# A change to a kernel

A Trainium2 kernel in Tile for eight cores. Each change is traced through the code before it is run; then its result is given, and at the end why.

## The inputs

From the reference program:

~~~python
kernel_name = 'mk_prb_d1_jaxref_r2_1632b0'
~~~

The reference program's inputs, by name, type and shape, before any split over the cores:

~~~text
L0_attn_x: bfloat16 [8, 1024, 512]
L0_attn_wq: bfloat16 [512, 16, 32]
L0_attn_wk: bfloat16 [512, 16, 32]
L0_attn_wv: bfloat16 [512, 16, 32]
L0_attn_wo: bfloat16 [512, 512]
L0_attn_omega: bfloat16 [128, 32]
L0_attn_ln1_g: bfloat16 [512]
L0_attn_ln1_b: bfloat16 [512]
L0_attn_w1: bfloat16 [512, 2048]
L0_attn_b1: bfloat16 [2048]
L0_attn_w2: bfloat16 [2048, 512]
L0_attn_b2: bfloat16 [512]
L0_attn_ln2_g: bfloat16 [512]
L0_attn_ln2_b: bfloat16 [512]
L0_ffn_W_r: bfloat16 [512, 512]
L0_ffn_W_k: bfloat16 [512, 512]
L0_ffn_W_v: bfloat16 [512, 512]
L0_ffn_mu_r: bfloat16 [512]
L0_ffn_mu_k: bfloat16 [512]
~~~

## The kernel

This version passes the check below.

~~~python
import math
import numpy as np
import ml_dtypes
from concourse import bass, mybir
from concourse.kernels.custom_comms.mesh import tile_mesh_allgather_device
BF = mybir.dt.bfloat16
F32 = mybir.dt.float32
ACT = mybir.ActivationFunctionType
ALU = mybir.AluOpType
AX = mybir.AxisListType
S, D, H, K, M, FF = 1024, 512, 16, 32, 128, 2048
NT = S // 128
NC4 = D // 128
KA = K + 1
def input_shard_spec():
    return {"L0_attn_x": (("core_a", "core_b", "hbm"), None, None)}
def _consts():
    p = np.arange(128)
    ident = np.eye(128)
    sel = np.zeros((128, 4, 128))
    for c in range(4):
        sel[(p % 16) == 4 * c + p // 32, c, :] = 1.0
    return np.concatenate([ident, sel.reshape(128, 512)], axis=1).astype(ml_dtypes.bfloat16)
def kernel(tc, ins, outs):
    nc = tc.nc
    out = outs[0]
    ins = {k: v[tuple(slice(None) for _ in v.shape)] for k, v in ins.items()}
    x = ins["L0_attn_x"]
    cst_d = nc.inline_tensor(_consts(), name="cst_tbl")
    sc = float(K) ** -0.25
    epsq = 1e-6 * math.sqrt(M)
    with (
        tc.tile_pool(name="w", bufs=1) as wp,
        tc.tile_pool(name="a", bufs=1) as ap_,
        tc.tile_pool(name="t", bufs=3) as tp,
        tc.tile_pool(name="sm", bufs=4) as sp,
        tc.tile_pool(name="ps", bufs=5, space=bass.MemoryType.PSUM) as ps,
        tc.tile_pool(name="pk", bufs=1, space=bass.MemoryType.PSUM) as pk,
        tc.tile_pool(name="pt", bufs=2, space=bass.MemoryType.PSUM) as pt,
        tc.tile_pool(name="dr", bufs=1, space=bass.MemoryType.DRAM) as dr,
    ):
        def mm(cols=512):
            return ps.tile([128, cols], F32, name="mm", tag="mm")
        x_sb = ap_.tile([128, NT, D], BF, name="x_sb")
        xr_ = x[0].rearrange("(i p) d -> p i d", p=128)
        cst = wp.tile([128, 640], BF, name="cst")
        nc.sync.dma_start(out=x_sb[:, 0:2], in_=xr_[:, 0:2])
        nc.scalar.dma_start(out=x_sb[:, 2:4], in_=xr_[:, 2:4])
        nc.sync.dma_start(out=x_sb[:, 4:6], in_=xr_[:, 4:6])
        nc.scalar.dma_start(out=x_sb[:, 6:8], in_=xr_[:, 6:8])
        nc.sync.dma_start(out=cst[:], in_=cst_d[:, :])
        ident = cst[:, 0:128]
        sel = cst[:, 128:640].rearrange("p (c m) -> p c m", c=4)
        def wload(name, ap, eng, a):
            t = wp.tile([128, a, ap.shape[-1]], BF, name=name)
            eng.dma_start(out=t[:], in_=ap.rearrange("(a p) n -> p a n", p=128))
            return t
        f2 = lambda a: a.rearrange("d h k -> d (h k)")
        om_l = wp.tile([128, 4, K], BF, name="om_l")
        nc.sync.dma_start(out=om_l[:], in_=ins["L0_attn_omega"].unsqueeze(1).to_broadcast([128, 4, K]))
        vec = wp.tile([32, 128], BF, name="vec")
        wqkv = wp.tile([128, 3, 4, D], BF, name="wqkv", tag="wA")
        wk, wv, wq = wqkv[:, 0], wqkv[:, 1], wqkv[:, 2]
        for t_, nm, eng in ((wk, "wk", nc.scalar), (wv, "wv", nc.sync), (wq, "wq", nc.scalar)):
            eng.dma_start(out=t_, in_=f2(ins["L0_attn_" + nm]).rearrange("(a p) n -> p a n", p=128))
        raw = tp.tile([128, 3, 4, D], BF, name="raw", tag="big", bufs=2)
        wk_r, wr_r, wv_r = raw[:, 0], raw[:, 1], raw[:, 2]
        for t_, nm, eng in ((wk_r, "W_k", nc.sync), (wr_r, "W_r", nc.scalar), (wv_r, "W_v", nc.sync)):
            eng.dma_start(out=t_, in_=ins["L0_ffn_" + nm].rearrange("(a p) n -> p a n", p=128))
        o = 0
        for nm in ("L0_ffn_mu_r", "L0_ffn_mu_k", "L0_attn_ln1_g", "L0_attn_ln1_b", "L0_attn_b1"):
            a = ins[nm]
            n = a.shape[0] // 128
            nc.sync.dma_start(out=vec[o:o + n, :], in_=a.rearrange("(a p) -> a p", p=128))
            o += n
        wo = wload("wo", ins["L0_attn_wo"], nc.scalar, 4)
        g2b = wp.tile([128, D], BF, name="g2b")
        lb2b = wp.tile([128, D], BF, name="lb2b")
        b2r = wp.tile([128, D], BF, name="b2r")
        nc.gpsimd.memset(b2r[:], 0.0)
        nc.sync.dma_start(out=g2b[:], in_=ins["L0_attn_ln2_g"].partition_broadcast(128))
        nc.sync.dma_start(out=lb2b[:], in_=ins["L0_attn_ln2_b"].partition_broadcast(128))
        nc.sync.dma_start(out=b2r[0:1, :], in_=ins["L0_attn_b2"].unsqueeze(0))
        w1 = wload("w1", ins["L0_attn_w1"], nc.sync, 4)
        mh = wp.tile([128, NT], F32, name="mh")
        nc.gpsimd.memset(mh[:], -0.5)
        epsw = wp.tile([128, 128], BF, name="epsw")
        nc.gpsimd.memset(epsw[:], epsq)
        ones1 = wp.tile([128, 128], BF, name="ones1")
        nc.gpsimd.memset(ones1[:], 1.0)
        bones = wp.tile([128, 4], BF, name="bones")
        nc.gpsimd.memset(bones[:], 0.0)
        for j in range(4):
            nc.gpsimd.memset(bones[32 * j:32 * j + 32, j:j + 1], 1.0)
        omB = wp.tile([128, 4, 128], BF, name="omB")
        nc.gpsimd.memset(omB[:], 0.0)
        omT = wp.tile([128, 128], BF, name="omT")
        tr = pt.tile([128, 8, 128], BF, name="tr", tag="tr")
        nc.tensor.transpose(tr[:, 0], om_l[:].rearrange("p a k -> p (a k)"), ident)
        nc.vector.tensor_copy(omT[:], tr[:, 0])
        for j in range(4):
            nc.vector.tensor_copy(omB[32 * j:32 * j + 32, j, :], omT[32 * j:32 * j + 32, :])
        vecT = wp.tile([128, 32], F32, name="vecT")
        tr = pt.tile([128, 8, 128], BF, name="tr", tag="tr")
        nc.tensor.transpose(tr[:, 0, 0:32], vec[:], ident[0:32, 0:32])
        nc.vector.tensor_copy(vecT[:], tr[:, 0, 0:32])
        muR, muK, g1, b1c, bff = (vecT[:, 0:4], vecT[:, 4:8], vecT[:, 8:12], vecT[:, 12:16], vecT[:, 16:32])
        def rstd_of(mv, n, eps):
            ve = sp.tile([128, n], F32, name="ve", tag=f"ve{n}")
            nc.vector.tensor_scalar(ve[:], mv[:, :, 1], eps, None, ALU.add)
            rs = sp.tile([128, n], F32, name="rs", tag=f"rs{n}")
            nc.gpsimd.tensor_tensor(rs[:], ve[:], mh[:, 0:n], ALU.pow)
            return rs
        xn = ap_.tile([128, NT, D], BF, name="xn")
        xnT = ap_.tile([128, NC4, S], BF, name="xnT")
        for q in range(4):
            mv = sp.tile([128, 2, 2], F32, name="mv", tag="mv2")
            for u in range(2):
                st = sp.tile([128, 6], F32, name="st", tag="st")
                nc.vector.bn_stats(st[:], x_sb[:, 2 * q + u])
                nc.vector.bn_aggr(mv[:, u], st[:])
            rs = rstd_of(mv, 2, 1e-5)
            for u in range(2):
                i = 2 * q + u
                nc.vector.tensor_scalar(xn[:, i], x_sb[:, i], mv[:, u, 0:1], rs[:, u:u + 1], ALU.subtract, ALU.mult)
            tr = pt.tile([128, 4, 2, 128], BF, name="tr", tag="tr")
            for u in range(2):
                for c in range(4):
                    nc.tensor.transpose(tr[:, c, u], xn[:, 2 * q + u, 128 * c:128 * c + 128], ident)
            nc.vector.tensor_copy(xnT[:, :, 256 * q:256 * q + 256], tr[:].rearrange("p c u t -> p c (u t)"))
        def proj_T(w, c, dst, pool_sq):
            for hf in range(2):
                p = mm()
                for kk in range(4):
                    nc.tensor.matmul(p[:], w[:, kk, 128 * c:128 * c + 128], xnT[:, kk, 512 * hf:512 * hf + 512],
                                     start=kk == 0, stop=kk == 3)
                nc.scalar.activation(dst[:, 512 * hf:512 * hf + 512], p[:], ACT.Copy, scale=sc)
            nc.gpsimd.tensor_tensor(pool_sq, dst, dst, ALU.mult)
        def kq_tiles(c):
            kT = tp.tile([128, S], BF, name="kT", tag="kT", bufs=2)
            kS = tp.tile([128, S], BF, name="kS", tag="kS", bufs=2)
            proj_T(wk, c, kT[:], kS[:])
            return kT, kS
        qT = ap_.tile([128, 4, S], BF, name="qT")
        qsq = ap_.tile([128, NT, 4, 4], F32, name="qsq")
        vA = ap_.tile([128, NT, H, KA], BF, name="vA")
        nc.gpsimd.memset(vA[:, :, :, K:KA], 1.0)
        kq = [kq_tiles(0)]
        for i in range(NT):
            p = mm()
            for kk in range(4):
                nc.tensor.matmul(p[:], xnT[:, kk, 128 * i:128 * i + 128], wv[:, kk], start=kk == 0, stop=kk == 3)
            nc.scalar.copy(vA[:, i, :, 0:K], p[:].rearrange("p (h k) -> p h k", k=K))
        kv = ap_.tile([128, H, KA], BF, name="kv")
        for c in range(4):
            if c < 3:
                kq.append(kq_tiles(c + 1))
            kT, kS = kq[c]
            sq = pk.tile([128, NT, 4], F32, name="sq", tag="sq")
            for i in range(NT):
                nc.tensor.matmul(sq[:, i], kS[:, 128 * i:128 * i + 128], bones[:], start=True, stop=True)
            nsq = sp.tile([128, NT, 4], F32, name="nsq", tag="nsq")
            nc.vector.tensor_scalar(nsq[:], sq[:], -0.5, None, ALU.mult)
            acc = pt.tile([128, 4, KA], F32, name="acc", tag="tr")
            for i in range(NT):
                p = mm()
                nc.tensor.matmul(p[:], kT[:, 128 * i:128 * i + 128], omB[:].rearrange("p a m -> p (a m)"),
                                 start=True, stop=True)
                nb = sp.tile([128, 4], F32, name="nb", tag="nb")
                nc.vector.reduce_max(nb[:], p[:].rearrange("p (a m) -> p a m", a=4), axis=AX.X, negate=True)
                nc.vector.tensor_tensor(nb[:], nb[:], nsq[:, i], ALU.add)
                e = tp.tile([128, 4, M], BF, name="e", tag="e")
                for j in range(4):
                    nc.scalar.activation(e[:, j], p[:, 128 * j:128 * j + 128], ACT.Exp, bias=nb[:, j:j + 1])
                for j in range(4):
                    nc.tensor.matmul(acc[:, j], e[:, j], vA[:, i, 4 * c + j], start=i == 0 and j == 0, stop=False,
                                     skip_group_check=True)
                nc.tensor.matmul(acc[:], epsw[:], vA[:, i, 4 * c:4 * c + 4], start=False, stop=i == NT - 1,
                                 skip_group_check=True)
            nc.vector.tensor_copy(kv[:, 4 * c:4 * c + 4], acc[:])
        for c in range(4):
            qS = tp.tile([128, S], BF, name="kS", tag="kS", bufs=2)
            proj_T(wq, c, qT[:, c], qS[:])
            sq = pk.tile([128, NT, 4], F32, name="sq", tag="sq")
            for i in range(NT):
                nc.tensor.matmul(sq[:, i], qS[:, 128 * i:128 * i + 128], bones[:], start=True, stop=True)
            nc.vector.tensor_scalar(qsq[:, :, c], sq[:], -0.5, None, ALU.mult)
        w2 = wp.tile([128, 16, D], BF, name="w2", tag="wA")
        nc.scalar.dma_start(out=w2[:], in_=ins["L0_attn_w2"].rearrange("(a p) n -> p a n", p=128))
        def wT(name, w, mul=None):
            t = wp.tile([128, 4, D], BF, name=name)
            for hb in range(2):
                tr = pt.tile([128, 2, 4, 128], BF, name="tr", tag="tr")
                for c in range(2):
                    for dch in range(4):
                        cc = 2 * hb + c
                        nc.tensor.transpose(tr[:, c, dch], w[:, dch, 128 * cc:128 * cc + 128], ident)
                src = tr[:].rearrange("p c d m -> p c (d m)")
                if mul is None:
                    nc.vector.tensor_copy(t[:, 2 * hb:2 * hb + 2], src)
                else:
                    nc.vector.tensor_scalar(t[:, 2 * hb:2 * hb + 2], src, mul, None, ALU.mult)
            return t
        xpT = ap_.tile([128, NC4, S], BF, name="xpT")
        F = x_sb
        xrT = xpT
        xkT = ap_.tile([128, 4, S], BF, name="xkT")
        mine = dr.tile([S, D], BF, name="mine")
        every = dr.tile([8 * S, D], BF, name="every")
        kact = ap_.tile([128, 4, 512], BF, name="kact")
        def attn_half(hf):
            t0 = 512 * hf
            bT = tp.tile([128, 512], BF, name="bT", tag="bT", bufs=1)
            for i in range(4):
                ti = 4 * hf + i
                mx = sp.tile([128, 4, 4], F32, name="mx", tag="mx")
                for c in range(4):
                    p = mm()
                    nc.tensor.matmul(p[:], qT[:, c, 128 * ti:128 * ti + 128], omB[:].rearrange("p a m -> p (a m)"),
                                     start=True, stop=True)
                    nc.vector.reduce_max(mx[:, c], p[:].rearrange("p (a m) -> p a m", a=4), axis=AX.X, negate=True)
                nb = sp.tile([128, 16], F32, name="nb16", tag="nb16")
                nc.vector.tensor_tensor(nb[:], qsq[:, ti].rearrange("p a b -> p (a b)"),
                                        mx[:].rearrange("p a b -> p (a b)"), ALU.add)
                hl = sp.tile([128, 4, 2, 16], BF, name="hl", tag="hl")
                nbb = nb[:].unsqueeze(1).to_broadcast([128, 4, 16])
                nc.vector.tensor_copy(hl[:, :, 0], nbb)
                nc.vector.tensor_tensor(hl[:, :, 1], nbb, hl[:, :, 0], ALU.subtract)
                tr = pt.tile([128, 128], BF, name="tr", tag="tr")
                nc.tensor.transpose(tr[:], hl[:].rearrange("p a b c -> p (a b c)"), ident)
                nc.vector.tensor_copy(bT[:, 128 * i:128 * i + 128], tr[:])
            eT = tp.tile([128, H, 512], BF, name="eT", tag="big", bufs=2)
            for c in range(4):
                pp = [mm() for _ in range(4)]
                for j in range(4):
                    r = slice(32 * j, 32 * j + 32)
                    nc.tensor.matmul(pp[j][:], omT[r, :], qT[r, c, t0:t0 + 512], start=True, stop=False)
                for j in range(4):
                    r = slice(32 * j, 32 * j + 32)
                    nc.tensor.matmul(pp[j][:], sel[r, c], bT[r, :], start=False, stop=True)
                for j in range(4):
                    nc.scalar.activation(eT[:, 4 * c + j], pp[j][:], ACT.Exp)
            x1T = tp.tile([128, 4, 512], BF, name="x1T", tag="x1T", bufs=1)
            for i in range(4):
                ti = 4 * hf + i
                sl = slice(128 * i, 128 * i + 128)
                att = tp.tile([128, H, K], BF, name="att", tag="att")
                for g in range(2):
                    nm = ps.tile([128, 8, KA], F32, name="nm", tag="mm")
                    nc.tensor.matmul(nm[:], epsw[:], kv[:, 8 * g:8 * g + 8], start=True, stop=False,
                                     skip_group_check=True)
                    for h in range(8):
                        nc.tensor.matmul(nm[:, h], eT[:, 8 * g + h, sl], kv[:, 8 * g + h], start=False, stop=h == 7,
                                         skip_group_check=True)
                    rd = sp.tile([128, 8], F32, name="rd", tag="rd")
                    nc.vector.reciprocal(rd[:], nm[:, :, K])
                    nc.vector.tensor_tensor(att[:, 8 * g:8 * g + 8], nm[:, :, 0:K],
                                            rd[:].unsqueeze(2).to_broadcast([128, 8, K]), ALU.mult)
                tr = pt.tile([128, 4, 128], BF, name="tr", tag="tr")
                for c in range(4):
                    nc.tensor.transpose(tr[:, c], att[:, 4 * c:4 * c + 4].rearrange("p a b -> p (a b)"), ident)
                aT = tp.tile([128, 4, 128], BF, name="aT", tag="aT")
                nc.vector.tensor_copy(aT[:], tr[:])
                y = mm()
                for c in range(4):
                    nc.tensor.matmul(y[:], aT[:, c], wo[:, c], start=c == 0, stop=False)
                nc.tensor.matmul(y[:], ident, xn[:, ti], start=False, stop=True)
                st = sp.tile([128, 6], F32, name="st", tag="st")
                mv = sp.tile([128, 1, 2], F32, name="mv1", tag="mv1")
                nc.vector.bn_stats(st[:], y[:])
                nc.vector.bn_aggr(mv[:, 0], st[:])
                rs = rstd_of(mv, 1, 1e-6)
                nm_ = sp.tile([128, 1], F32, name="nmr", tag="nmr")
                nc.vector.scalar_tensor_tensor(nm_[:], mv[:, 0, 0:1], -1.0, rs[:], ALU.mult, ALU.mult)
                xh = tp.tile([128, D], BF, name="xh", tag="xh")
                nc.scalar.activation(xh[:], y[:], ACT.Identity, bias=nm_[:], scale=rs[:])
                tr = pt.tile([128, 4, 128], BF, name="tr", tag="tr")
                for c in range(4):
                    nc.tensor.transpose(tr[:, c], xh[:, 128 * c:128 * c + 128], ident)
                for c in range(4):
                    nc.vector.tensor_scalar(x1T[:, c, sl], tr[:, c], g1[:, c:c + 1], b1c[:, c:c + 1],
                                            ALU.mult, ALU.add)
            return x1T
        def ffn_half(hf, x1T):
            gT = tp.tile([128, 16, 512], BF, name="gT", tag="big", bufs=2)
            for f in range(16):
                p = mm()
                for kk in range(4):
                    nc.tensor.matmul(p[:], w1[:, kk, 128 * f:128 * f + 128], x1T[:, kk], start=kk == 0, stop=kk == 3)
                nc.scalar.activation(gT[:, f], p[:], ACT.Gelu, bias=bff[:, f:f + 1])
            for i in range(4):
                ti = 4 * hf + i
                sl = slice(128 * i, 128 * i + 128)
                y = mm()
                nc.tensor.matmul(y[:], ones1[:], b2r[:], start=True, stop=False, skip_group_check=True)
                for c in range(4):
                    nc.tensor.matmul(y[:, 128 * c:128 * c + 128], x1T[:, c, sl], ident, start=False, stop=False,
                                     skip_group_check=True)
                for f in range(16):
                    nc.tensor.matmul(y[:], gT[:, f, sl], w2[:, f], start=False, stop=f == 15, skip_group_check=True)
                st = sp.tile([128, 6], F32, name="st", tag="st")
                mv = sp.tile([128, 1, 2], F32, name="mv1", tag="mv1")
                nc.vector.bn_stats(st[:], y[:])
                nc.vector.bn_aggr(mv[:, 0], st[:])
                rs = rstd_of(mv, 1, 1e-6)
                z = tp.tile([128, D], BF, name="z", tag="z")
                nc.vector.tensor_scalar(z[:], y[:], mv[:, 0, 0:1], rs[:], ALU.subtract, ALU.mult)
                z2 = tp.tile([128, D], BF, name="z2", tag="z2")
                nc.vector.tensor_tensor(z2[:], z[:], g2b[:], ALU.mult)
                nc.vector.tensor_tensor(z2[:], z2[:], F[:, ti], ALU.add)
                nc.sync.dma_start(out=mine[128 * ti:128 * ti + 128, :], in_=z2[:])
        def mix():
            nc.gpsimd.memset(xpT[:, :, 0:1], 0.0)
            nc.gpsimd.tensor_copy(xpT[:, :, 1:S], xnT[:, :, 0:S - 1])
            for c in range(4):
                dT = tp.tile([128, S], BF, name="dT", tag="dT", bufs=1)
                nc.gpsimd.tensor_tensor(dT[:], xnT[:, c], xpT[:, c], ALU.subtract)
                nc.vector.scalar_tensor_tensor(xkT[:, c], dT[:], muK[:, c:c + 1], xpT[:, c], ALU.mult, ALU.add)
                nc.vector.scalar_tensor_tensor(xrT[:, c], dT[:], muR[:, c:c + 1], xpT[:, c], ALU.mult, ALU.add)
        def rwkv_half(hf):
            t0 = 512 * hf
            for dch in range(4):
                p = mm()
                for kk in range(4):
                    nc.tensor.matmul(p[:], WkT[:, kk, 128 * dch:128 * dch + 128], xkT[:, kk, t0:t0 + 512],
                                     start=kk == 0, stop=kk == 3)
                rl = tp.tile([128, 512], BF, name="rl", tag="rl")
                nc.scalar.activation(rl[:], p[:], ACT.Relu)
                nc.vector.tensor_tensor(kact[:, dch], rl[:], rl[:], ALU.mult)
            for i in range(4):
                ti = 4 * hf + i
                sl = slice(128 * i, 128 * i + 128)
                p = mm()
                for kk in range(4):
                    nc.tensor.matmul(p[:], xrT[:, kk, 128 * ti:128 * ti + 128], WrT[:, kk], start=kk == 0, stop=kk == 3)
                th = tp.tile([128, D], BF, name="th", tag="th")
                nc.scalar.activation(th[:], p[:], ACT.Tanh, scale=0.5)
                p = mm()
                for kk in range(4):
                    nc.tensor.matmul(p[:], kact[:, kk, sl], WvT[:, kk], start=kk == 0, stop=kk == 3)
                fo = tp.tile([128, D], BF, name="fo", tag="fo")
                nc.vector.scalar_tensor_tensor(fo[:], th[:], 1.0, p[:], ALU.add, ALU.mult)
                nc.gpsimd.tensor_tensor(fo[:], fo[:], x_sb[:, ti], ALU.add)
                nc.gpsimd.tensor_tensor(F[:, ti], fo[:], lb2b[:], ALU.add)
        mix()
        x1T0 = attn_half(0)
        WkT = wT("WkT", wk_r)
        WrT = wT("WrT", wr_r)
        WvT = wT("WvT", wv_r, 0.5)
        rwkv_half(0)
        rwkv_half(1)
        ffn_half(0, x1T0)
        x1T1 = attn_half(1)
        ffn_half(1, x1T1)
        tile_mesh_allgather_device(tc, every[:], mine[:], replica_groups=[list(range(8))])
        nc.sync.dma_start(out=out[:, :, :].rearrange("b s d -> (b s) d"), in_=every[:])
~~~

## The check

Each version is built for the chip and then run in the instruction-level simulator with its race detector on. The run must end, and the outputs must be finite and agree with the reference within bounds. A version can fail by a data race, a semaphore race, a deadlock, NaN or inf, wrong values, a read of memory that it has not written, or a refusal by the build. The simulator fills memory that was never written with NaN and refuses most reads of bytes that still belong to an earlier tile. Tile gives a tile its slot at its first write; tiles of one tag take their slots in the order in which the code first writes them, while other ready work may be reordered; a deadlock over slots is found when the kernel is built.

## Change 1, to the kernel above

~~~diff
--- before.py
+++ after.py
@@ -2,7 +2,7 @@
 import numpy as np
 import ml_dtypes
 from concourse import bass, mybir
-from concourse.kernels.custom_comms.mesh import tile_mesh_allgather_device
+from concourse.libnrt import PhysicalAddress, get_dma_mask_from_physical, logical_to_physical_core_id
 BF = mybir.dt.bfloat16
 F32 = mybir.dt.float32
 ACT = mybir.ActivationFunctionType
@@ -12,6 +12,7 @@
 NT = S // 128
 NC4 = D // 128
 KA = K + 1
+NARM = 256
 def input_shard_spec():
     return {"L0_attn_x": (("core_a", "core_b", "hbm"), None, None)}
 def _consts():
@@ -34,64 +35,80 @@
         tc.tile_pool(name="a", bufs=1) as ap_,
         tc.tile_pool(name="t", bufs=3) as tp,
         tc.tile_pool(name="sm", bufs=4) as sp,
-        tc.tile_pool(name="ps", bufs=5, space=bass.MemoryType.PSUM) as ps,
+        tc.tile_pool(name="ps", bufs=4, space=bass.MemoryType.PSUM) as ps,
+        tc.tile_pool(name="pr", bufs=2, space=bass.MemoryType.PSUM) as pr,
         tc.tile_pool(name="pk", bufs=1, space=bass.MemoryType.PSUM) as pk,
-        tc.tile_pool(name="pt", bufs=2, space=bass.MemoryType.PSUM) as pt,
+        tc.tile_pool(name="pt", bufs=1, space=bass.MemoryType.PSUM) as pt,
         tc.tile_pool(name="dr", bufs=1, space=bass.MemoryType.DRAM) as dr,
     ):
-        def mm(cols=512):
-            return ps.tile([128, cols], F32, name="mm", tag="mm")
+        def mm(shape=(128, 512), dt=F32):
+            return ps.tile(list(shape), dt, name="mm", tag="mm")
+        def rm(shape=(128, 512), dt=F32):
+            return pr.tile(list(shape), dt, name="rm", tag="rm")
         x_sb = ap_.tile([128, NT, D], BF, name="x_sb")
         xr_ = x[0].rearrange("(i p) d -> p i d", p=128)
         cst = wp.tile([128, 640], BF, name="cst")
-        nc.sync.dma_start(out=x_sb[:, 0:2], in_=xr_[:, 0:2])
+        mh = wp.tile([128, NT], F32, name="mh")
+        nc.gpsimd.memset(mh[:], -0.5)
+        jnk = wp.tile([128, 1], F32, name="jnk")
+        nc.gpsimd.memset(jnk[:], 1.0)
+        nc.gpsimd.tensor_tensor(jnk[:], jnk[:], mh[:, 0:1], ALU.pow)
+        wqkv = wp.tile([128, 3, 4, D], BF, name="wqkv", tag="wA")
+        wk, wv, wq = wqkv[:, 0], wqkv[:, 1], wqkv[:, 2]
+        om_l = wp.tile([128, 4, K], BF, name="om_l")
+        vec = wp.tile([32, 128], BF, name="vec")
+        f2 = lambda a: a.rearrange("d h k -> d (h k)")
+        wap = lambda a: a.rearrange("(a p) n -> p a n", p=128)
+        nc.sync.dma_start(out=x_sb[:, 0:1], in_=xr_[:, 0:1])
+        nc.scalar.dma_start(out=cst[:], in_=cst_d[:, :])
+        nc.sync.dma_start(out=x_sb[:, 1:2], in_=xr_[:, 1:2])
         nc.scalar.dma_start(out=x_sb[:, 2:4], in_=xr_[:, 2:4])
-        nc.sync.dma_start(out=x_sb[:, 4:6], in_=xr_[:, 4:6])
-        nc.scalar.dma_start(out=x_sb[:, 6:8], in_=xr_[:, 6:8])
-        nc.sync.dma_start(out=cst[:], in_=cst_d[:, :])
+        nc.sync.dma_start(out=wk, in_=wap(f2(ins["L0_attn_wk"])))
+        nc.scalar.dma_start(out=x_sb[:, 4:8], in_=xr_[:, 4:8])
+        nc.sync.dma_start(out=om_l[:], in_=ins["L0_attn_omega"].unsqueeze(1).to_broadcast([128, 4, K]))
+        o = 0
+        for nm in ("L0_ffn_mu_r", "L0_ffn_mu_k", "L0_attn_ln1_g", "L0_attn_ln1_b", "L0_attn_b2", "L0_attn_b1"):
+            a = ins[nm]
+            n = min(a.shape[0] // 128, 12) if nm == "L0_attn_b1" else a.shape[0] // 128
+            nc.gpsimd.dma_start(out=vec[o:o + n, :], in_=a.rearrange("(a p) -> a p", p=128)[0:n])
+            o += n
+        vec2 = wp.tile([4, 128], BF, name="vec2")
+        nc.gpsimd.dma_start(out=vec2[:], in_=ins["L0_attn_b1"].rearrange("(a p) -> a p", p=128)[12:16])
+        nc.sync.dma_start(out=wv, in_=wap(f2(ins["L0_attn_wv"])))
+        nc.scalar.dma_start(out=wq, in_=wap(f2(ins["L0_attn_wq"])))
+        r4 = lambda name: tp.tile([128, 4, 512], BF, name=name, tag="r4", bufs=4)
+        wk_r, wr_r, wv_r = r4("wk_r"), r4("wr_r"), r4("wv_r")
+        for t_, nm, eng in ((wk_r, "W_k", nc.sync), (wr_r, "W_r", nc.sync), (wv_r, "W_v", nc.sync)):
+            eng.dma_start(out=t_[:], in_=wap(ins["L0_ffn_" + nm]))
+        wo = wp.tile([128, 4, D], BF, name="wo")
+        nc.sync.dma_start(out=wo[:], in_=wap(ins["L0_attn_wo"]))
+        w1 = wp.tile([128, 4, FF], BF, name="w1")
+        nc.sync.dma_start(out=w1[:], in_=wap(ins["L0_attn_w1"]))
+        g2b = wp.tile([128, D], BF, name="g2b")
+        lb2b = wp.tile([128, D], BF, name="lb2b")
+        nc.sync.dma_start(out=g2b[:], in_=ins["L0_attn_ln2_g"].partition_broadcast(128))
+        nc.sync.dma_start(out=lb2b[:], in_=ins["L0_attn_ln2_b"].partition_broadcast(128))
         ident = cst[:, 0:128]
         sel = cst[:, 128:640].rearrange("p (c m) -> p c m", c=4)
-        def wload(name, ap, eng, a):
-            t = wp.tile([128, a, ap.shape[-1]], BF, name=name)
-            eng.dma_start(out=t[:], in_=ap.rearrange("(a p) n -> p a n", p=128))
-            return t
-        f2 = lambda a: a.rearrange("d h k -> d (h k)")
-        om_l = wp.tile([128, 4, K], BF, name="om_l")
-        nc.sync.dma_start(out=om_l[:], in_=ins["L0_attn_omega"].unsqueeze(1).to_broadcast([128, 4, K]))
-        vec = wp.tile([32, 128], BF, name="vec")
-        wqkv = wp.tile([128, 3, 4, D], BF, name="wqkv", tag="wA")
-        wk, wv, wq = wqkv[:, 0], wqkv[:, 1], wqkv[:, 2]
-        for t_, nm, eng in ((wk, "wk", nc.scalar), (wv, "wv", nc.sync), (wq, "wq", nc.scalar)):
-            eng.dma_start(out=t_, in_=f2(ins["L0_attn_" + nm]).rearrange("(a p) n -> p a n", p=128))
-        raw = tp.tile([128, 3, 4, D], BF, name="raw", tag="big", bufs=2)
-        wk_r, wr_r, wv_r = raw[:, 0], raw[:, 1], raw[:, 2]
-        for t_, nm, eng in ((wk_r, "W_k", nc.sync), (wr_r, "W_r", nc.scalar), (wv_r, "W_v", nc.sync)):
-            eng.dma_start(out=t_, in_=ins["L0_ffn_" + nm].rearrange("(a p) n -> p a n", p=128))
-        o = 0
-        for nm in ("L0_ffn_mu_r", "L0_ffn_mu_k", "L0_attn_ln1_g", "L0_attn_ln1_b", "L0_attn_b1"):
-            a = ins[nm]
-            n = a.shape[0] // 128
-            nc.sync.dma_start(out=vec[o:o + n, :], in_=a.rearrange("(a p) -> a p", p=128))
-            o += n
-        wo = wload("wo", ins["L0_attn_wo"], nc.scalar, 4)
-        g2b = wp.tile([128, D], BF, name="g2b")
-        lb2b = wp.tile([128, D], BF, name="lb2b")
-        b2r = wp.tile([128, D], BF, name="b2r")
-        nc.gpsimd.memset(b2r[:], 0.0)
-        nc.sync.dma_start(out=g2b[:], in_=ins["L0_attn_ln2_g"].partition_broadcast(128))
-        nc.sync.dma_start(out=lb2b[:], in_=ins["L0_attn_ln2_b"].partition_broadcast(128))
-        nc.sync.dma_start(out=b2r[0:1, :], in_=ins["L0_attn_b2"].unsqueeze(0))
-        w1 = wload("w1", ins["L0_attn_w1"], nc.sync, 4)
-        mh = wp.tile([128, NT], F32, name="mh")
-        nc.gpsimd.memset(mh[:], -0.5)
-        epsw = wp.tile([128, 128], BF, name="epsw")
-        nc.gpsimd.memset(epsw[:], epsq)
-        ones1 = wp.tile([128, 128], BF, name="ones1")
-        nc.gpsimd.memset(ones1[:], 1.0)
-        bones = wp.tile([128, 4], BF, name="bones")
-        nc.gpsimd.memset(bones[:], 0.0)
-        for j in range(4):
-            nc.gpsimd.memset(bones[32 * j:32 * j + 32, j:j + 1], 1.0)
+        def rstd_of(mv, n, eps):
+            ve = sp.tile([128, n], F32, name="ve", tag=f"ve{n}")
+            nc.vector.tensor_scalar(ve[:], mv[:, :, 1], eps, None, ALU.add)
+            rs = sp.tile([128, n], F32, name="rs", tag=f"rs{n}")
+            nc.gpsimd.tensor_tensor(rs[:], ve[:], mh[:, 0:n], ALU.pow)
+            return rs
+        xn = ap_.tile([128, NT, D], BF, name="xn")
+        xnT = ap_.tile([128, NC4, S], BF, name="xnT")
+        for i in range(NT):
+            mv = sp.tile([128, 1, 2], F32, name="mv", tag="mv1")
+            st = sp.tile([128, 6], F32, name="st", tag="st")
+            nc.vector.bn_stats(st[:], x_sb[:, i])
+            nc.vector.bn_aggr(mv[:, 0], st[:])
+            rs = rstd_of(mv, 1, 1e-5)
+            nc.vector.tensor_scalar(xn[:, i], x_sb[:, i], mv[:, 0, 0:1], rs[:, 0:1], ALU.subtract, ALU.mult)
+            tr = mm((128, 4, 128), BF)
+            for c in range(4):
+                nc.tensor.transpose(tr[:, c], xn[:, i, 128 * c:128 * c + 128], ident)
+            nc.scalar.copy(xnT[:, :, 128 * i:128 * i + 128], tr[:])
         omB = wp.tile([128, 4, 128], BF, name="omB")
         nc.gpsimd.memset(omB[:], 0.0)
         omT = wp.tile([128, 128], BF, name="omT")
@@ -100,69 +117,51 @@
         nc.vector.tensor_copy(omT[:], tr[:, 0])
         for j in range(4):
             nc.vector.tensor_copy(omB[32 * j:32 * j + 32, j, :], omT[32 * j:32 * j + 32, :])
-        vecT = wp.tile([128, 32], F32, name="vecT")
-        tr = pt.tile([128, 8, 128], BF, name="tr", tag="tr")
-        nc.tensor.transpose(tr[:, 0, 0:32], vec[:], ident[0:32, 0:32])
-        nc.vector.tensor_copy(vecT[:], tr[:, 0, 0:32])
-        muR, muK, g1, b1c, bff = (vecT[:, 0:4], vecT[:, 4:8], vecT[:, 8:12], vecT[:, 12:16], vecT[:, 16:32])
-        def rstd_of(mv, n, eps):
-            ve = sp.tile([128, n], F32, name="ve", tag=f"ve{n}")
-            nc.vector.tensor_scalar(ve[:], mv[:, :, 1], eps, None, ALU.add)
-            rs = sp.tile([128, n], F32, name="rs", tag=f"rs{n}")
-            nc.gpsimd.tensor_tensor(rs[:], ve[:], mh[:, 0:n], ALU.pow)
-            return rs
-        xn = ap_.tile([128, NT, D], BF, name="xn")
-        xnT = ap_.tile([128, NC4, S], BF, name="xnT")
-        for q in range(4):
-            mv = sp.tile([128, 2, 2], F32, name="mv", tag="mv2")
-            for u in range(2):
-                st = sp.tile([128, 6], F32, name="st", tag="st")
-                nc.vector.bn_stats(st[:], x_sb[:, 2 * q + u])
-                nc.vector.bn_aggr(mv[:, u], st[:])
-            rs = rstd_of(mv, 2, 1e-5)
-            for u in range(2):
-                i = 2 * q + u
-                nc.vector.tensor_scalar(xn[:, i], x_sb[:, i], mv[:, u, 0:1], rs[:, u:u + 1], ALU.subtract, ALU.mult)
-            tr = pt.tile([128, 4, 2, 128], BF, name="tr", tag="tr")
-            for u in range(2):
-                for c in range(4):
-                    nc.tensor.transpose(tr[:, c, u], xn[:, 2 * q + u, 128 * c:128 * c + 128], ident)
-            nc.vector.tensor_copy(xnT[:, :, 256 * q:256 * q + 256], tr[:].rearrange("p c u t -> p c (u t)"))
+        bones = wp.tile([128, 4], BF, name="bones")
+        nc.gpsimd.memset(bones[:], 0.0)
+        for j in range(4):
+            nc.gpsimd.memset(bones[32 * j:32 * j + 32, j:j + 1], 1.0)
+        epsw = wp.tile([128, 128], BF, name="epsw")
+        nc.gpsimd.memset(epsw[:], epsq)
+        vA = ap_.tile([128, NT, H, KA], BF, name="vA")
+        nc.gpsimd.memset(vA[:, :, :, K:KA], 1.0)
         def proj_T(w, c, dst, pool_sq):
             for hf in range(2):
                 p = mm()
-                for kk in range(4):
-                    nc.tensor.matmul(p[:], w[:, kk, 128 * c:128 * c + 128], xnT[:, kk, 512 * hf:512 * hf + 512],
-                                     start=kk == 0, stop=kk == 3)
-                nc.scalar.activation(dst[:, 512 * hf:512 * hf + 512], p[:], ACT.Copy, scale=sc)
-            nc.gpsimd.tensor_tensor(pool_sq, dst, dst, ALU.mult)
+                t = slice(512 * hf, 512 * hf + 512)
+                for kk in range(4):
+                    nc.tensor.matmul(p[:], w[:, kk, 128 * c:128 * c + 128], xnT[:, kk, t], start=kk == 0, stop=kk == 3)
+                nc.scalar.activation(dst[:, t], p[:], ACT.Copy, scale=sc)
+                nc.gpsimd.tensor_tensor(pool_sq[:, t], dst[:, t], dst[:, t], ALU.mult)
         def kq_tiles(c):
             kT = tp.tile([128, S], BF, name="kT", tag="kT", bufs=2)
-            kS = tp.tile([128, S], BF, name="kS", tag="kS", bufs=2)
-            proj_T(wk, c, kT[:], kS[:])
+            kS = tp.tile([128, S], BF, name="kS", tag="kS", bufs=3)
+            proj_T(wk, c, kT, kS)
             return kT, kS
         qT = ap_.tile([128, 4, S], BF, name="qT")
         qsq = ap_.tile([128, NT, 4, 4], F32, name="qsq")
-        vA = ap_.tile([128, NT, H, KA], BF, name="vA")
-        nc.gpsimd.memset(vA[:, :, :, K:KA], 1.0)
         kq = [kq_tiles(0)]
-        for i in range(NT):
+        def v_proj(i):
             p = mm()
             for kk in range(4):
                 nc.tensor.matmul(p[:], xnT[:, kk, 128 * i:128 * i + 128], wv[:, kk], start=kk == 0, stop=kk == 3)
             nc.scalar.copy(vA[:, i, :, 0:K], p[:].rearrange("p (h k) -> p h k", k=K))
+        def square_sums(src, dst):
+            sq = pt.tile([128, NT, 4], F32, name="sq", tag="tr")
+            for i in range(NT):
+                nc.tensor.matmul(sq[:, i], src[:, 128 * i:128 * i + 128], bones[:], start=True, stop=True)
+            nc.vector.tensor_scalar(dst, sq[:], -0.5, None, ALU.mult)
         kv = ap_.tile([128, H, KA], BF, name="kv")
         for c in range(4):
-            if c < 3:
-                kq.append(kq_tiles(c + 1))
             kT, kS = kq[c]
-            sq = pk.tile([128, NT, 4], F32, name="sq", tag="sq")
+            nsq = sp.tile([128, NT, 4], F32, name="nsq", tag="nsq")
+            square_sums(kS, nsq[:])
+            acc = pk.tile([128, 4, KA], F32, name="acc", tag="pk")
             for i in range(NT):
-                nc.tensor.matmul(sq[:, i], kS[:, 128 * i:128 * i + 128], bones[:], start=True, stop=True)
-            nsq = sp.tile([128, NT, 4], F32, name="nsq", tag="nsq")
-            nc.vector.tensor_scalar(nsq[:], sq[:], -0.5, None, ALU.mult)
-            acc = pt.tile([128, 4, KA], F32, name="acc", tag="tr")
-            for i in range(NT):
+                if c == 0:
+                    v_proj(i)
+                if i == 4 and c < 3:
+                    kq.append(kq_tiles(c + 1))
                 p = mm()
                 nc.tensor.matmul(p[:], kT[:, 128 * i:128 * i + 128], omB[:].rearrange("p a m -> p (a m)"),
                                  start=True, stop=True)
@@ -172,45 +171,34 @@
                 e = tp.tile([128, 4, M], BF, name="e", tag="e")
                 for j in range(4):
                     nc.scalar.activation(e[:, j], p[:, 128 * j:128 * j + 128], ACT.Exp, bias=nb[:, j:j + 1])
-                for j in range(4):
-                    nc.tensor.matmul(acc[:, j], e[:, j], vA[:, i, 4 * c + j], start=i == 0 and j == 0, stop=False,
-                                     skip_group_check=True)
-                nc.tensor.matmul(acc[:], epsw[:], vA[:, i, 4 * c:4 * c + 4], start=False, stop=i == NT - 1,
+                nc.tensor.matmul(acc[:], epsw[:], vA[:, i, 4 * c:4 * c + 4], start=i == 0, stop=False,
                                  skip_group_check=True)
+                for j in range(4):
+                    nc.tensor.matmul(acc[:, j], e[:, j], vA[:, i, 4 * c + j], start=False,
+                                     stop=i == NT - 1 and j == 3, skip_group_check=True)
             nc.vector.tensor_copy(kv[:, 4 * c:4 * c + 4], acc[:])
+        vecT = wp.tile([128, 36], F32, name="vecT")
+        tr = pt.tile([128, 8, 128], BF, name="tr", tag="tr")
+        nc.tensor.transpose(tr[:, 0, 0:32], vec[:], ident[0:32, 0:32])
+        nc.tensor.transpose(tr[:, 0, 32:36], vec2[:], ident[0:4, 0:4])
+        nc.vector.tensor_copy(vecT[:], tr[:, 0, 0:36])
+        muR, muK, g1, b1c, b2c, bff = (vecT[:, 0:4], vecT[:, 4:8], vecT[:, 8:12], vecT[:, 12:16], vecT[:, 16:20],
+                                       vecT[:, 20:36])
+        omu = wp.tile([128, 8], F32, name="omu")
+        nc.vector.tensor_scalar(omu[:], vecT[:, 0:8], -1.0, 1.0, ALU.mult, ALU.add)
         for c in range(4):
-            qS = tp.tile([128, S], BF, name="kS", tag="kS", bufs=2)
-            proj_T(wq, c, qT[:, c], qS[:])
-            sq = pk.tile([128, NT, 4], F32, name="sq", tag="sq")
-            for i in range(NT):
-                nc.tensor.matmul(sq[:, i], qS[:, 128 * i:128 * i + 128], bones[:], start=True, stop=True)
-            nc.vector.tensor_scalar(qsq[:, :, c], sq[:], -0.5, None, ALU.mult)
+            qS = tp.tile([128, S], BF, name="kS", tag="kS", bufs=3)
+            proj_T(wq, c, qT[:, c], qS)
+            square_sums(qS, qsq[:, :, c])
         w2 = wp.tile([128, 16, D], BF, name="w2", tag="wA")
-        nc.scalar.dma_start(out=w2[:], in_=ins["L0_attn_w2"].rearrange("(a p) n -> p a n", p=128))
-        def wT(name, w, mul=None):
-            t = wp.tile([128, 4, D], BF, name=name)
-            for hb in range(2):
-                tr = pt.tile([128, 2, 4, 128], BF, name="tr", tag="tr")
-                for c in range(2):
-                    for dch in range(4):
-                        cc = 2 * hb + c
-                        nc.tensor.transpose(tr[:, c, dch], w[:, dch, 128 * cc:128 * cc + 128], ident)
-                src = tr[:].rearrange("p c d m -> p c (d m)")
-                if mul is None:
-                    nc.vector.tensor_copy(t[:, 2 * hb:2 * hb + 2], src)
-                else:
-                    nc.vector.tensor_scalar(t[:, 2 * hb:2 * hb + 2], src, mul, None, ALU.mult)
-            return t
-        xpT = ap_.tile([128, NC4, S], BF, name="xpT")
+        nc.sync.dma_start(out=w2[:], in_=wap(ins["L0_attn_w2"]))
         F = x_sb
-        xrT = xpT
+        xrT = ap_.tile([128, 4, S], BF, name="xrT")
         xkT = ap_.tile([128, 4, S], BF, name="xkT")
-        mine = dr.tile([S, D], BF, name="mine")
-        every = dr.tile([8 * S, D], BF, name="every")
         kact = ap_.tile([128, 4, 512], BF, name="kact")
-        def attn_half(hf):
+        def q_feat(hf):
             t0 = 512 * hf
-            bT = tp.tile([128, 512], BF, name="bT", tag="bT", bufs=1)
+            bT = tp.tile([128, 512], BF, name="bT", tag="bT", bufs=2)
             for i in range(4):
                 ti = 4 * hf + i
                 mx = sp.tile([128, 4, 4], F32, name="mx", tag="mx")
@@ -240,13 +228,16 @@
                     nc.tensor.matmul(pp[j][:], sel[r, c], bT[r, :], start=False, stop=True)
                 for j in range(4):
                     nc.scalar.activation(eT[:, 4 * c + j], pp[j][:], ACT.Exp)
-            x1T = tp.tile([128, 4, 512], BF, name="x1T", tag="x1T", bufs=1)
+            return eT
+        def attn_half(hf, eT):
+            x1T = r4("x1T")
+            x1b = r4("x1b")
             for i in range(4):
                 ti = 4 * hf + i
                 sl = slice(128 * i, 128 * i + 128)
-                att = tp.tile([128, H, K], BF, name="att", tag="att")
+                att = tp.tile([128, H, K], BF, name="att", tag="att", bufs=2)
                 for g in range(2):
-                    nm = ps.tile([128, 8, KA], F32, name="nm", tag="mm")
+                    nm = mm((128, 8, KA))
                     nc.tensor.matmul(nm[:], epsw[:], kv[:, 8 * g:8 * g + 8], start=True, stop=False,
                                      skip_group_check=True)
                     for h in range(8):
@@ -259,7 +250,7 @@
                 tr = pt.tile([128, 4, 128], BF, name="tr", tag="tr")
                 for c in range(4):
                     nc.tensor.transpose(tr[:, c], att[:, 4 * c:4 * c + 4].rearrange("p a b -> p (a b)"), ident)
-                aT = tp.tile([128, 4, 128], BF, name="aT", tag="aT")
+                aT = tp.tile([128, 4, 128], BF, name="aT", tag="aT", bufs=2)
                 nc.vector.tensor_copy(aT[:], tr[:])
                 y = mm()
                 for c in range(4):
@@ -270,33 +261,33 @@
                 nc.vector.bn_stats(st[:], y[:])
                 nc.vector.bn_aggr(mv[:, 0], st[:])
                 rs = rstd_of(mv, 1, 1e-6)
-                nm_ = sp.tile([128, 1], F32, name="nmr", tag="nmr")
-                nc.vector.scalar_tensor_tensor(nm_[:], mv[:, 0, 0:1], -1.0, rs[:], ALU.mult, ALU.mult)
-                xh = tp.tile([128, D], BF, name="xh", tag="xh")
-                nc.scalar.activation(xh[:], y[:], ACT.Identity, bias=nm_[:], scale=rs[:])
-                tr = pt.tile([128, 4, 128], BF, name="tr", tag="tr")
+                xh = tp.tile([128, D], BF, name="xh", tag="xh", bufs=2)
+                nc.vector.tensor_scalar(xh[:], y[:], mv[:, 0, 0:1], rs[:], ALU.subtract, ALU.mult)
+                tr = pk.tile([128, 4, 128], BF, name="tr", tag="pk")
                 for c in range(4):
                     nc.tensor.transpose(tr[:, c], xh[:, 128 * c:128 * c + 128], ident)
                 for c in range(4):
                     nc.vector.tensor_scalar(x1T[:, c, sl], tr[:, c], g1[:, c:c + 1], b1c[:, c:c + 1],
                                             ALU.mult, ALU.add)
-            return x1T
-        def ffn_half(hf, x1T):
+            for c in range(4):
+                nc.gpsimd.tensor_scalar(x1b[:, c], x1T[:, c], b2c[:, c:c + 1], None, ALU.add)
+            return x1T, x1b
+        def ffn_half(hf, x1T, x1b, send):
             gT = tp.tile([128, 16, 512], BF, name="gT", tag="big", bufs=2)
             for f in range(16):
-                p = mm()
+                p = rm()
                 for kk in range(4):
                     nc.tensor.matmul(p[:], w1[:, kk, 128 * f:128 * f + 128], x1T[:, kk], start=kk == 0, stop=kk == 3)
                 nc.scalar.activation(gT[:, f], p[:], ACT.Gelu, bias=bff[:, f:f + 1])
             for i in range(4):
                 ti = 4 * hf + i
                 sl = slice(128 * i, 128 * i + 128)
-                y = mm()
-                nc.tensor.matmul(y[:], ones1[:], b2r[:], start=True, stop=False, skip_group_check=True)
-                for c in range(4):
-                    nc.tensor.matmul(y[:, 128 * c:128 * c + 128], x1T[:, c, sl], ident, start=False, stop=False,
+                y = rm()
+                nc.tensor.matmul(y[:], gT[:, 0, sl], w2[:, 0], start=True, stop=False, skip_group_check=True)
+                for c in range(4):
+                    nc.tensor.matmul(y[:, 128 * c:128 * c + 128], x1b[:, c, sl], ident, start=False, stop=False,
                                      skip_group_check=True)
-                for f in range(16):
+                for f in range(1, 16):
                     nc.tensor.matmul(y[:], gT[:, f, sl], w2[:, f], start=False, stop=f == 15, skip_group_check=True)
                 st = sp.tile([128, 6], F32, name="st", tag="st")
                 mv = sp.tile([128, 1, 2], F32, name="mv1", tag="mv1")
@@ -305,52 +296,89 @@
                 rs = rstd_of(mv, 1, 1e-6)
                 z = tp.tile([128, D], BF, name="z", tag="z")
                 nc.vector.tensor_scalar(z[:], y[:], mv[:, 0, 0:1], rs[:], ALU.subtract, ALU.mult)
-                z2 = tp.tile([128, D], BF, name="z2", tag="z2")
-                nc.vector.tensor_tensor(z2[:], z[:], g2b[:], ALU.mult)
-                nc.vector.tensor_tensor(z2[:], z2[:], F[:, ti], ALU.add)
-                nc.sync.dma_start(out=mine[128 * ti:128 * ti + 128, :], in_=z2[:])
-        def mix():
-            nc.gpsimd.memset(xpT[:, :, 0:1], 0.0)
-            nc.gpsimd.tensor_copy(xpT[:, :, 1:S], xnT[:, :, 0:S - 1])
+                nc.vector.tensor_tensor(z[:], z[:], g2b[:], ALU.mult)
+                send(ti, z)
+        def wT(name, w, mul=None):
+            t = wp.tile([128, 4, D], BF, name=name)
+            for hb in range(2):
+                tr = rm((128, 2, 4, 128), BF)
+                for c in range(2):
+                    for dch in range(4):
+                        cc = 2 * hb + c
+                        nc.tensor.transpose(tr[:, c, dch], w[:, dch, 128 * cc:128 * cc + 128], ident)
+                src = tr[:].rearrange("p c d m -> p c (d m)")
+                if mul is None:
+                    nc.vector.tensor_copy(t[:, 2 * hb:2 * hb + 2], src)
+                else:
+                    nc.vector.tensor_scalar(t[:, 2 * hb:2 * hb + 2], src, mul, None, ALU.mult)
+            return t
+        def mix(dst, mu, om1):
             for c in range(4):
-                dT = tp.tile([128, S], BF, name="dT", tag="dT", bufs=1)
-                nc.gpsimd.tensor_tensor(dT[:], xnT[:, c], xpT[:, c], ALU.subtract)
-                nc.vector.scalar_tensor_tensor(xkT[:, c], dT[:], muK[:, c:c + 1], xpT[:, c], ALU.mult, ALU.add)
-                nc.vector.scalar_tensor_tensor(xrT[:, c], dT[:], muR[:, c:c + 1], xpT[:, c], ALU.mult, ALU.add)
-        def rwkv_half(hf):
+                ya = tp.tile([128, S], BF, name="ya", tag="kT", bufs=2)
+                za = tp.tile([128, S], BF, name="za", tag="kS", bufs=3)
+                nc.gpsimd.tensor_scalar(ya[:], xnT[:, c], mu[:, c:c + 1], None, ALU.mult)
+                nc.gpsimd.memset(za[:, 0:1], 0.0)
+                nc.gpsimd.tensor_scalar(za[:, 1:S], xnT[:, c, 0:S - 1], om1[:, c:c + 1], None, ALU.mult)
+                nc.vector.tensor_tensor(dst[:, c], ya[:], za[:], ALU.add)
+        def rwkv_half(hf, WkT, WrT, WvT):
             t0 = 512 * hf
             for dch in range(4):
-                p = mm()
+                p = rm()
                 for kk in range(4):
                     nc.tensor.matmul(p[:], WkT[:, kk, 128 * dch:128 * dch + 128], xkT[:, kk, t0:t0 + 512],
                                      start=kk == 0, stop=kk == 3)
-                rl = tp.tile([128, 512], BF, name="rl", tag="rl")
+                rl = tp.tile([128, 512], BF, name="rl", tag="rl", bufs=2)
                 nc.scalar.activation(rl[:], p[:], ACT.Relu)
                 nc.vector.tensor_tensor(kact[:, dch], rl[:], rl[:], ALU.mult)
             for i in range(4):
                 ti = 4 * hf + i
                 sl = slice(128 * i, 128 * i + 128)
-                p = mm()
+                p = rm()
                 for kk in range(4):
                     nc.tensor.matmul(p[:], xrT[:, kk, 128 * ti:128 * ti + 128], WrT[:, kk], start=kk == 0, stop=kk == 3)
-                th = tp.tile([128, D], BF, name="th", tag="th")
+                th = tp.tile([128, D], BF, name="th", tag="th", bufs=2)
                 nc.scalar.activation(th[:], p[:], ACT.Tanh, scale=0.5)
-                p = mm()
+                p = rm()
                 for kk in range(4):
                     nc.tensor.matmul(p[:], kact[:, kk, sl], WvT[:, kk], start=kk == 0, stop=kk == 3)
-                fo = tp.tile([128, D], BF, name="fo", tag="fo")
+                fo = tp.tile([128, D], BF, name="fo", tag="fo", bufs=2)
                 nc.vector.scalar_tensor_tensor(fo[:], th[:], 1.0, p[:], ALU.add, ALU.mult)
                 nc.gpsimd.tensor_tensor(fo[:], fo[:], x_sb[:, ti], ALU.add)
                 nc.gpsimd.tensor_tensor(F[:, ti], fo[:], lb2b[:], ALU.add)
-        mix()
-        x1T0 = attn_half(0)
+        land = nc.dram_tensor("land", [8, S, D], BF)
+        fin = ap_.tile([128, 2, 2, D], BF, name="fin")
+        eT0 = q_feat(0)
         WkT = wT("WkT", wk_r)
         WrT = wT("WrT", wr_r)
         WvT = wT("WvT", wv_r, 0.5)
-        rwkv_half(0)
-        rwkv_half(1)
-        ffn_half(0, x1T0)
-        x1T1 = attn_half(1)
-        ffn_half(1, x1T1)
-        tile_mesh_allgather_device(tc, every[:], mine[:], replica_groups=[list(range(8))])
-        nc.sync.dma_start(out=out[:, :, :].rearrange("b s d -> (b s) d"), in_=every[:])
+        a0 = attn_half(0, eT0)
+        eT1 = q_feat(1)
+        a1 = attn_half(1, eT1)
+        mix(xkT, muK, omu[:, 4:8])
+        mix(xrT, muR, omu[:, 0:4])
+        rwkv_half(0, WkT, WrT, WvT)
+        rwkv_half(1, WkT, WrT, WvT)
+        with tc.collective(replica_groups=[list(range(8))], shared_outs=[land[:, :, :]], sems=4) as cc:
+            def send(ti, z):
+                g, u = ti // 2, ti % 2
+                f = fin[:, g % 2]
+                nc.vector.tensor_tensor(f[:, u], z[:], F[:, ti], ALU.add)
+                if u == 0:
+                    return
+                rows = slice(256 * g, 256 * g + 256)
+                nc.sync.dma_start(out=out[0, rows, :].rearrange("(u p) d -> p u d", p=128), in_=f)
+                for arm in tc.SwitchCoreId([mybir.EngineType.Pool, mybir.EngineType.SP], n=NARM):
+                    rank = arm.logical % 8
+                    if rank == 0:
+                        cc.wait_entry_barrier(synchronizes=[])
+                        cc.wait_inc(cc.sems[g], 80, acquire=[land[:, rows, :]])
+                        nc.sync.dma_start(out=out[1:8, rows, :].rearrange("r s d -> r (s d)"),
+                                          in_=land[1:8, rows, :].rearrange("r s d -> r (s d)"))
+                        continue
+                    dst = logical_to_physical_core_id(arm.logical % 128 - rank, arm.node_id_4, trn_type="TRN2")
+                    pa = PhysicalAddress.from_phys(dst)
+                    cc.remote_dma(land[rank, rows, :].rearrange("(u p) d -> p u d", p=128), f,
+                                  remote_sem=cc.sems[g], pid=pa.pnc, routing_id=pa.rid,
+                                  dma_engine_mask=get_dma_mask_from_physical(arm.pa.phys, dst))
+            ffn_half(0, *a0, send)
+            ffn_half(1, *a1, send)
~~~

### Trace

1. Hunks in order.
   - Import: the allgather helper goes; physical-address helpers arrive. `NARM = 256`.
   - Pools: `ps` 5→4, new `pr` 2, `pk` 1, `pt` 2→1; helpers `mm(shape, dt)` and `rm`.
   - Loads: reordered; `vec` now holds b2 and 12 rows of b1, `vec2` the last 4; raw weights move to tag `r4` with 4 slots; `jnk` is new; `b2r` and `ones1` go.
   - Norm loop: per tile i, transposes in `mm`, evacuated by ScalarE.
   - Projection: `kS` 3 slots; `v_proj` and `kq_tiles` move into the c/i loop; `sq` in tag `tr`, `acc` in tag `pk`, epsilon matmul first.
   - `vecT` 36 columns; `omu`; `w2` on sync; separate `xrT`.
   - Attention is split into `q_feat` and `attn_half`; `x1b` carries b2; `xh` on VectorE with `tr` in `pk`.
   - `ffn_half` uses `rm` and `send`; `wT` uses `rm`; `mix` is rewritten on tags `kT`/`kS`.
   - Gather: `land`, `fin`, `tc.collective(... sems=4)`, `SwitchCoreId`, remote DMAs to rank 0.

2. PSUM: 4 + 2 + 1 + 1 = 8 tiles, each padded to one bank. The largest, among them `[128, 512]` F32 and `rm((128, 2, 4, 128), BF)`, are 2048 B. All eight banks are used and none exceeded.

3. SBUF, bytes per partition.
   - `w`: wA 16384, w1 16384, wo 4096, three transposed weights 12288, cst 1280, g2b/lb2b/omB 3072, others about 1500: about 55004.
   - `a`: six of 8192 = 49152, vA 8448, kv 1056, qsq 512, kact 4096, fin 4096: 67360.
   - `t`: r4 16384, big 32768, kT 4096, kS 6144, e 3072, bT 2048, six two-slot 1 KiB tags 12288, z 3072: 79872.
   - `sm`: under 3 KiB.
   - Sum about 205000, against about 208 KiB usable. It fits, with over 7 KB spare.

4. Vector rows: mu_r 0–3, mu_k 4–7, ln1_g 8–11, ln1_b 12–15, b2 16–19, b1 20–31 since `min(16, 12)` = 12. `vec2` gets b1 rows 12–15. Transposes fill columns 0:32 and 32:36, and `bff = vecT[:, 20:36]` is 16 wide. Every row is written before the transpose. Both transposes have even counts on 4-byte starts, so the two-slot writes described in the Trainium skill's "PSUM — Partial Sum Buffer" page land at their own addresses.

5. Does any single-slot tag lock up? `tr` in `pt` is first written as omega, sq(0..3), vec, q sq(0..3), then for each half four hl and then four att. Each is evacuated by the VectorE read printed after its writes, and none needs a later `tr`. `pk`: acc(0) to acc(3) are each released by the `kv` copy; then the `xh` transposes. No `pk` tile is opened inside an open `acc`. No cycle.

6. `r4`, 4 slots, first writes wk_r, wr_r, wv_r, x1T0, x1b0, x1T1, x1b1. The fifth needs wk_r's slot, freed by `wT("WkT", wk_r)`, coded before `attn_half(0)` and using only `pr`. The sixth and seventh take wr_r and wv_r, freed likewise. `big`: eT0, eT1, gT0, gT1; gT0 waits for `attn_half(0)`, gT1 for `attn_half(1)`, both earlier in the code.

7. `mm` with four slots: could `pp = [mm() for _ in range(4)]` starve? All four are opened by the omega matmuls and closed by the `sel` matmuls, which need only `bT`. The tiles producing `bT` come earlier and are released by `reduce_max`. It closes. Row tile j writes only `pp[j]`, and a slot is reused only after its Exp has read it.

8. K loop. At c=0, i=0, `v_proj(0)` writes `vA[:, 0, :, 0:K]` before acc reads it, and `memset(vA[:, :, :, K:KA], 1.0)` covers the ones. At i=4 `kq_tiles(1)` takes the second kT slot. At c=1, i=4 `kq_tiles(2)` takes kT0's slot, last read at c=0, i=7. At c=3 nothing is added. `kq[c]` exists when c starts.

9. `acc`: the first matmul is now `epsw` with `start=i == 0` over all 132 columns, clearing the bits and writing every column; all later ones accumulate. The `y` of `ffn_half` opens with `gT[:, 0]` over 512 columns, then the 128-column identity matmuls add `x1b`. That matches the zero-region rule of the same PSUM page: one `first_mm` per group. Other groups live in other banks.

10. Mix: `omu` = 1 − mu; `mix(xkT, muK, omu[:, 4:8])` and `mix(xrT, muR, omu[:, 0:4])` pair the right halves. x·mu + shifted x·(1−mu) equals the old dT·mu + xp. `za[:, 0:1]` is zeroed and 1:S filled, so no unwritten byte is read. The GpSimd operands are all SBUF. `x1b` = x1 + b2 by a per-partition column, correct in the transposed layout.

11. `send`: ti = 0 writes `f[:, 0]` and returns; ti = 1 fills `f[:, 1]`, g = 0. The local DMA writes `out[0, 0:256]`. The middle ti = 5 gives g = 2, buffer 0 again; the last ti = 7 gives g = 3, buffer 1. Could ti = 4 overwrite `fin[:, 0]` while the g = 0 remote DMA still reads it? The same Tile access `f` is the remote DMA's source operand, so a write-after-read edge is recorded; the local completion inside `remote_dma` is not printed. Nothing printed breaks it.

12. Semaphores: each `cc.sems[g]` is used for one g only, so no round can fill another's count. The wait is 80 from seven senders. If each sender posted 16 the total would be 112 and 80 could pass early. Each send carries `dma_engine_mask=get_dma_mask_from_physical(...)`, so the increment may depend on the engines in the mask. Three senders at 16 and four at 8 give 48 + 32 = 80, a split that fits two dies of four cores. The mask function is left out, so the number cannot be proved here; it is consistent with a full count.

13. Entry: rank 0 sends nothing and calls `cc.wait_entry_barrier`; the senders' wait for its readiness would lie inside `remote_dma`, not printed. Rank 0 reads `land[1:8, rows]` after `acquire=[land[:, rows, :]]`, and senders write `land[rank, rows]` for ranks 1–7, so each byte read has one writer. `land[0]` is never read.

14. Outputs: on rank 0, `out[0]` comes from its own tiles and `out[1:8]` from `land`, all four row groups. Other ranks write only `out[0]`, with their own rows, where the earlier kernel filled every rank's `out`. Which core's output is compared is left out; the code is written for rank 0 alone.

15. Weighing: the compute closes on space, slots, accumulation groups and arithmetic. What remains open is the 80 count and the rank-0-only output, both resting on unseen lines and both consistent with a deliberate gather to one core. The riskiest new access is rank 0's read of `land[1:8, rows]`, closed by `cc.wait_inc(cc.sems[g], 80, acquire=[land[:, rows, :]])` if 80 is the full count. The forecast is a pass, with an early wait as the leading alternative.

Verdict before the run: it passes the check (chance of passing: 66 in 100).

### Result

The version passed the check.

## Why change 1 passed

A near version produced NaN or inf:

~~~text
concourse.bass_interp.WorkerFailure: Worker process crashed during simulation: 2 (exit code 1), 3 (exit code 1)
Worker 2 raised bass_rust.NonfiniteError: land has 917504 nan elements, 100%
(The other workers' errors are in this exception's `raised`, and on stderr.)
~~~

From that version to this one:

~~~diff
--- before.py
+++ after.py
@@ -368,9 +368,11 @@
                 rows = slice(256 * g, 256 * g + 256)
                 nc.sync.dma_start(out=out[0, rows, :].rearrange("(u p) d -> p u d", p=128), in_=f)
-                for arm in tc.SwitchCoreId([mybir.EngineType.Pool], n=NARM):
+                for arm in tc.SwitchCoreId([mybir.EngineType.Pool, mybir.EngineType.SP], n=NARM):
                     rank = arm.logical % 8
                     if rank == 0:
                         cc.wait_entry_barrier(synchronizes=[])
-                        cc.wait_inc(cc.sems[g], 80, acquire=[land[:, :, :]])
+                        cc.wait_inc(cc.sems[g], 80, acquire=[land[:, rows, :]])
+                        nc.sync.dma_start(out=out[1:8, rows, :].rearrange("r s d -> r (s d)"),
+                                          in_=land[1:8, rows, :].rearrange("r s d -> r (s d)"))
                         continue
                     dst = logical_to_physical_core_id(arm.logical % 128 - rank, arm.node_id_4, trn_type="TRN2")
@@ -379,6 +381,4 @@
                                   remote_sem=cc.sems[g], pid=pa.pnc, routing_id=pa.rid,
                                   dma_engine_mask=get_dma_mask_from_physical(arm.pa.phys, dst))
-                nc.sync.dma_start(out=out[1:8, rows, :].rearrange("r s d -> r (s d)"),
-                                  in_=land[1:8, rows, :].rearrange("r s d -> r (s d)"))
             ffn_half(0, *a0, send)
             ffn_half(1, *a1, send)
~~~

The riskiest place is the read of `land[1:8, rows, :]`. Every sender targets `arm.logical % 128 - rank`, rank 0 of its group, so only rank 0's `land` ever receives data.

The near version issued the read after the `SwitchCoreId` loop, on every core. The message fits: "land has 917504 nan elements, 100%" is 7 × 256 × 512, exactly one read of `land[1:8, rows, :]`. It was raised on worker 2; worker 3 also crashed, its error not printed. Rank 0's read waits for the same count of 80 in both versions (in the near version a read after the join waits for the largest count over the arms), and that read is clean here. So worker 2 is another rank: its `land` had no writer and no count could have helped.

Here the DMA stands inside `if rank == 0:`, before `continue`, with SP added to the switch's engines because `nc.sync` issues it. Other ranks never read `land`.

On rank 0, `cc.wait_inc(cc.sems[g], 80, acquire=[land[:, rows, :]])` executes nothing itself; by the tool's settled behaviour it makes this core's later reads of the acquired buffer wait for the count. The DMA reads exactly those rows, and each `g` has its own semaphore. Why 80 is the full count is not printed; the run is consistent with it.

The deciding rule comes from the code and the message: a per-core buffer that only the senders fill may be read only on the core that senders write. A run on a chip is not run.

The trace in hindsight. The forecast was right. Step 13 decided it, naming the `acquire=` line and finding one writer for each byte that rank 0 reads; step 14 saw that other ranks write only `out[0]`. Neither said that moving the read out of the rank 0 arm would read unwritten memory. Step 12 guessed how 80 arises (48 + 32); steps 11, 12 and 13 leaned on the unprinted body of `remote_dma` or the mask function. The pass settles, for the simulator, that the rank-0-only output is accepted and that the 80 count and the reuse of `fin` raised no error; it does not prove the 48 + 32 split.

To carry over. When a gather to all cores becomes a send to one core, check that each read of the landing buffer sits inside the arm of the core that receives, after the wait that acquires those rows.
